# A change to a kernel

A Trainium2 kernel in raw Bass. Each change is traced through the code before it is run; then its result is given, and at the end why.

## The kernel

This version passes the check below. Parts that the changes do not touch are left out, as marked.

~~~python
import numpy as np
import concourse.bass as bass
from concourse import mybir
from contextlib import ExitStack
F32 = mybir.dt.float32
ALU = mybir.AluOpType
ACT = mybir.ActivationFunctionType
AX = mybir.AxisListType
P = 128
D = 256
KD = D // P
NB = 4
CTX = 192
EPS = 1e-5
START = 1
NPRE = 64
S0 = 512
T = NPRE + S0
# ... lines 19 to 22 left out
KI = DI // P
DS = 16
# ... lines 25 to 27 left out
EDGE = 2.0 ** -11
NBC = 2 * DS
# ... lines 30 to 36 left out
A_DTB = A_CB + KI
A_LOG = A_DTB + KI
A_COLS = A_LOG + KI * DS
B_OUT = 0
B_D = B_OUT + KI * D
B_COLS = B_D + KI
NXZ = 2 * KI
HK = KI // 2
HC = HK * T
NJ = 2 * DS
NDA = 4
NUH = 6
SLOT = [j % 6 for j in range(12)] + [j % 5 for j in range(NJ - 12)]
# ... lines 50 to 67 stand in the diff
    if isinstance(n, int):
        return prep * min(n + 1, NU) + end * max(n - 1, 0)
    return prep * (n + 1) + end * (n - 1)
def mamba_stack(nc, hT, IDENT, wa, wb, x_t, ctx_t, pre_w, ones, fin_norm):
    ctx = ExitStack()
    with ctx:
        def sb(name, shape, d=F32):
            return ctx.enter_context(nc.sbuf_tensor(name, shape, d))
        def sem(name):
            return ctx.enter_context(nc.semaphore(name))
        steps = []
        def step(name):
            steps.append(sem(name))
            return steps[-1]
        WA = sb("WA", [P, A_COLS])
# ... lines 83 to 85 left out
        EPSC = sb("EPSC", [P, 1])
        HN = sb("HN", [P, KD, T])
        RSTD = sb("RSTD", [P, T])
        XPAD = sb("XPAD", [P, KI, PAD + T])
        E = XPAD[:, :, 0:T]
        LG = sb("LG", [P, KI, T])
        XS = sb("XS", [P, 2 * KI * T])
        ZS = sb("ZS", [P, 2 * KI * T])
        DT = sb("DT", [P, 2 * KI * T])
        DTX = sb("DTX", [P, 2 * KI * T])
        NEGA = sb("NEGA", [P, 2 * KI * DS])
        ALOG = sb("ALOG", [P, KI * DS])
        BCF = sb("BCF", [NXP, T])
        BC = sb("BC", [P, NBB, 2, T])
        bc_rows = nc.dram_tensor("bc_rows", (2, NBC * T), F32, kind="Internal").ap()
# ... lines 101 to 107 left out
        s_wa = sem("s_wa")
# ... lines 109 to 112 left out
        s_full = step("s_full")
        s_free = step("s_free")
        s_sq = step("s_sq")
        s_rstd = step("s_rstd")
        s_hn = step("s_hn")
        s_xi = step("s_xi")
        s_z = step("s_z")
        s_conv = step("s_conv")
        s_xs = step("s_xs")
        s_bcf = step("s_bcf")
# ... lines 123 to 128 stand in the diff
        s_scan = step("s_scan")
        s_hc = step("s_hc")
        s_y = step("s_y")
        s_gate = step("s_gate")
        s_add = step("s_add")
        s_oc = step("s_oc")
        s_yv = step("s_yv")
        s_tail = step("s_tail")
        s_dv = step("s_dv")
        s_ac = step("s_ac")
# ... lines 139 to 151 left out
        with nc.Block() as block:
            @block.sync
            def _(sp):
                for s in steps:
                    sp.sem_inc(s, START)
        with nc.Block() as block:
            @block.sync
            def _(sp):
                sp.dma_start(ONES[:, :], ones).then_inc(s_const, 16)
                sp.dma_start(FIN[:, :], fin_norm).then_inc(s_const, 16)
                sp.dma_start(hT[:, :, :].rearrange("p k (b t) -> p k b t", t=T)[:, 0, :, NPRE:T],
                             x_t[:, 0, :, :]).then_inc(s_h, 16)
                sp.dma_start(hT[:, :, :].rearrange("p k (b t) -> p k b t", t=T)[:, 1, :, NPRE:T],
                             x_t[:, 1, :, :]).then_inc(s_h, 16)
                sp.dma_start(XS[:, 0:2 * NB * NPRE], ctx_t).then_inc(s_h, 16)
                sp.dma_start(ZS[:, 0:2 * 2 * D], pre_w).then_inc(s_h, 16)
                def layer(w, n):
                    return w[bass.ds(n // NB, 1), :, :].rearrange("o p c -> (o p) c")
                def load_a(n):
                    if not isinstance(n, int) or n:
                        sp.wait_ge(s_dt, START + n)
                    sp.dma_start(WA[:, :], layer(wa, n)).then_inc(s_wa, 16)
                def load_b(n):
                    if not isinstance(n, int) or n:
                        sp.wait_ge(s_tail, START + n)
                    sp.dma_start(WB[:, :], layer(wb, n)).then_inc(s_wb, 16)
                def load_state(n, s):
                    if s >= NBB or not isinstance(n, int) or n:
                        sp.wait_ge(s_hc, START + n * NJ + 2 * (s - NBB + 1))
                    row = bc_rows[bass.ds(n % 2, 1), 2 * s * T:(2 * s + 2) * T]
                    sp.dma_start(BC[:, s % NBB, :, :].rearrange("p a t -> p (a t)"),
                                 row.broadcast_to([P, 2 * T])).then_inc(s_bc[s % NBB], 16)
                def store_rows(n):
                    sp.wait_ge(s_bcf, START + n + 1)
                    sp.dma_start(bc_rows[bass.ds(n % 2, 1), :].rearrange("o (r t) -> (o r) t", t=T),
                                 BCF[0:NBC, :]).then_inc(s_rows, 16)
                    sp.wait_ge(s_rows, 16 * n + 16)
                def body(n, scan, prep, end):
                    if not scan:
                        if prep:
# ... lines 192 to 198 left out
                    for s in range(NBB, DS):
                        load_state(n, s)
                        if s == 12 and end:
                            load_b(n)
                    if prep:
# ... lines 204 to 208 left out
                windows(sp, body, NU - 2)
            @block.tensor
            def _(pe):
                pe.wait_ge(s_const, 32)
                pe.wait_ge(s_h, 64)
                ctx_in = XS[:, 0:2 * NB * NPRE].rearrange("p (k n) -> p k n", k=2)
# ... lines 215 to 222 left out
                mid = LG[:, 0:2, 0:256]
# ... lines 224 to 232 left out
                def body(n, scan, prep, end):
                    uses, base = window_uses(prep, end), before(n, N_PREP, N_END)
                    par = n % 2
                    nxt = n + 1
                    npar = nxt % 2
                    done = [0]
                    def use(kind, i):
                        assert uses[done[0]] == (kind, i)
                        if scan or end or done[0]:
# ... lines 242 to 249 left out
                    def prep_step(kind, i):
                        use(kind, i)
                        if kind == "ms":
                            pe.wait_ge(s_sq, START + nxt + 1)
                            for k in range(KD):
                                mm = halves(P, ONES[:, :], cut(HN[:, k, :]), k == 0, k == KD - 1)
                        if kind == "xz":
                            if i == 0:
                                pe.wait_ge(s_wa, 16 * nxt + 16)
                                pe.wait_ge(s_hn, START + nxt + 1)
                            for k in range(KD):
                                mm = halves(P, w_in[:, k, i * P:(i + 1) * P], cut(HN[:, k, :]), k == 0, k == KD - 1)
                        if kind == "xp":
                            pe.wait_ge(s_xs, START + nxt + 1)
                            for k in range(KI):
                                mm = halves(NXP, w_xp[:, k, :],
                                            lambda a, k=k: XS[:, bass.ds(npar * (KI * T) + k * T + a * HT, HT)],
                                            k == 0, k == KI - 1)
                        if kind == "dt":
                            if i == 0:
                                pe.wait_ge(s_bcf, START + nxt + 1)
                            mm = halves(P, w_dto[:, i * P:(i + 1) * P], cut(BCF[NBC:NXP, :]), True, True)
                        mm.then_inc(s_full, 1)
                    def add_up(s, h, first_of):
                        j = 2 * s + h
                        pe.wait_ge(s_hc, START + first_of * NJ + j + 1)
                        for a, b in YSEG:
                            mm = pe.matmul(Y[:, h * YHALF + a:h * YHALF + b], IDENT[:, :], UH[:, SLOT[j], a:b],
                                           start=(s == 0), stop=(s == DS - 1))
                        mm.then_inc(s_y, 1)
                    def project(m):
                        use("O", m)
                        if m == 0:
                            pe.wait_ge(s_yv, START + n)
                            pe.wait_ge(s_wb, 16 * n)
                        for k in range(KI):
                            mm = halves(P, w_out[:, k, m * P:(m + 1) * P], cut(LG[:, k, :]), k == 0, k == KI - 1)
                        mm.then_inc(s_full, 1)
                    for s in range(DS):
# ... lines 289 to 306 stand in the diff
                    pe.wait_ge(s_sq, START + NU + b + 1)
                    pe.wait_ge(s_free, START + ALL + b)
                    for k in range(KD):
                        for a in range(2):
                            mm = pe.matmul(PAIR[:, a, 0:256], ONES[:, :], HN[:, k, a * 256:(a + 1) * 256], start=(k == 0), stop=(k == KD - 1))
                    mm.then_inc(s_full, 1)
            @block.scalar
            def _(act):
                links = [0]
                act.preload_act_table_set("silu_and_others")
                for m in range(KD):
                    act.wait_ge(s_pmm, START + m + 1)
                    act.activation(LG[:, m, 0:256], Y[:, 512 * m:512 * m + 256], ACT.Silu).then_inc(s_pact, 1)
                hv = hT[:, :, :].rearrange("p k (b t) -> p k b t", t=T)
                act.wait_ge(s_pmm, START + 2 * KD)
                for m in range(KD):
                    act.activation(hv[:, m, :, 0:NPRE],
                                   Y[:, 1024 + 512 * m:1024 + 512 * m + 256].rearrange("p (b t) -> p b t", b=NB),
                                   ACT.Copy).then_inc(s_pact, 1)
                act.preload_act_table_set("natural_log_exp_and_others")
                def body(n, scan, prep, end):
                    uses, base = window_uses(prep, end), before(n, N_PREP, N_END)
                    par = n % 2
                    nxt = n + 1
# ... lines 331 to 337 stand in the diff
                        ins.then_inc(s_ac, 1)
                        if wait:
                            act.wait_ge(s_ac, START + nxt * k0 + step[0])
                    def full(kind, i):
                        act.wait_ge(s_full, START + base + uses.index((kind, i)) + 1)
                    def squares():
                        if end:
                            act.wait_ge(s_tail, START + n - 1)
                        if not scan:
                            act.wait_ge(s_pact, START + 2 * KD)
                            act.wait_ge(s_h, 64)
                        act.activation(HN[:, :, :], hT[:, :, bass.ds(hb, T)], ACT.Square).then_inc(s_sq, 1)
                    def prep_read(kind, i):
                        full(kind, i)
                        if kind == "ms":
                            own(act.activation(half(RSTD[:, :]), pair, ACT.Ln, bias=EPSC[:, 0:1]))
                            act.sem_inc(s_free, 1)
                            act.activation(RSTD[:, :], RSTD[:, :], ACT.Exp, scale=-0.5).then_inc(s_rstd, 1)
                        if kind == "xz" and i < KI:
                            act.activation(half(XPAD[:, i, PAD:PAD + T]), pair, ACT.Copy).then_inc(s_xi, 1)
                            act.wait_ge(s_xi, START + nxt * KI + i + 1)
                            act.sem_inc(s_free, 1)
                        if kind == "xz" and i >= KI:
                            if i == KI and end:
                                act.wait_ge(s_yv, START + n)
                            act.activation(half(ZS[:, bass.ds(off + (i - KI) * T, T)]), pair, ACT.Copy).then_inc(s_z, 1)
                            act.wait_ge(s_z, START + nxt * KI + i - KI + 1)
                            act.sem_inc(s_free, 1)
                        if kind == "xp":
                            if scan:
                                act.wait_ge(s_rows, 16 * nxt)
                            act.activation(half(BCF[:, :]), PAIR[0:NXP, :, 0:HT], ACT.Copy).then_inc(s_bcf, 1)
                            act.wait_ge(s_bcf, START + nxt + 1)
                            act.sem_inc(s_free, 1)
                        if kind == "dt":
                            if i == 0:
                                act.wait_ge(s_conv, START + nxt * KI + KI)
                            bias = WA[:, A_DTB + i:A_DTB + i + 1]
# ... lines 376 to 388 stand in the diff
                        own(act.activation(XS[:, bass.ds(off, KI * T)], XS[:, bass.ds(off, KI * T)], ACT.Silu), wait=False)
                        own(act.activation(ZS[:, bass.ds(off, KI * T)], ZS[:, bass.ds(off, KI * T)], ACT.Silu))
                        act.sem_inc(s_xs, 1)
                        act.preload_act_table_set("natural_log_exp_and_others")
                    def decay(s, h):
                        j = 2 * s + h
                        if j >= NDA or end:
                            act.wait_ge(s_scan, START + n * NJ + j - NDA + 1)
                        for c in range(HK):
                            cc = h * HK + c
                            ins = act.activation(DA[:, j % NDA, c * T + 1:(c + 1) * T],
# ... lines 400 to 408 stand in the diff
                            act.wait_ge(s_add, START + (n - 1) * KD + m)
                        elif prep:
                            act.wait_ge(s_hn, START + n + 2)
                        act.activation(half(RSTD[:, :]), pair, ACT.Copy).then_inc(s_oc, 1)
                        act.wait_ge(s_oc, START + (n - 1) * KD + m + 1)
# ... lines 414 to 435 stand in the diff
                for b in range(NB):
                    act.wait_ge(s_tail, START + NU)
                    if b:
                        act.wait_ge(s_fin, START + b)
                    act.activation(HN[:, :, 0:S0], hT[:, :, b * T + NPRE:(b + 1) * T], ACT.Square).then_inc(s_sq, 1)
                    act.wait_ge(s_full, START + ALL + b + 1)
                    act.activation(RSTD[:, 0:S0].rearrange("p (a n) -> p a n", a=2), PAIR[:, :, 0:256], ACT.Ln,
                                   bias=EPSC[:, 0:1]).then_inc(s_free, 1)
                    act.wait_ge(s_free, START + ALL + b + 1)
                    act.activation(RSTD[:, 0:S0], RSTD[:, 0:S0], ACT.Exp, scale=-0.5).then_inc(s_rstd, 1)
            @block.gpsimd
            def _(pool):
                pool.memset(EPSC[:, :], EPS).then_inc(s_zero, 1)
                pool.memset(DA[:, :, :], 0.0).then_inc(s_zero, 1)
                def body(n, scan, prep, end):
                    if not scan:
                        return
                    for j in range(NJ):
                        pool.wait_ge(s_scan, START + n * NJ + j + 1)
                        h = UH[:, SLOT[j], :].rearrange("p (c t) -> p c t", c=HK)
                        pool.tensor_tensor(h, h, BC[:, (j // 2) % NBB, 1, :].unsqueeze(1).broadcast_to([P, HK, T]),
                                           ALU.mult).then_inc(s_hc, 1)
                windows(pool, body)
            @block.vector
            def _(dve):
                def body(n, scan, prep, end):
                    par = n % 2
                    nxt = n + 1
                    npar = nxt % 2
                    off = npar * (KI * T)
                    eoff = off
                    hb = (nxt % NB) * T
# ... lines 468 to 470 left out
                    def own(ins):
                        step[0] += 1
                        ins.then_inc(s_dv, 1)
                        dve.wait_ge(s_dv, START + start + step[0])
                    def norm():
                        dve.wait_ge(s_rstd, START + nxt + 1)
                        dve.wait_ge(s_wa, 16 * nxt + 16)
                        for k in range(KD):
                            ins = dve.scalar_tensor_tensor(out=HN[:, k, :], in0=hT[:, k, bass.ds(hb, T)],
                                                           scalar=WA[:, A_NORM + k:A_NORM + k + 1],
                                                           in1=RSTD[:, :], op0=ALU.mult, op1=ALU.mult)
                        ins.then_inc(s_hn, 1)
                    def conv(c):
                        if c == 0:
                            own(dve.memset(XPAD[:, :, 0:PAD], 0.0))
                        dve.wait_ge(s_xi, START + nxt * KI + c + 1)
                        dst = XS[:, bass.ds(off + c * T, T)]
                        w = WA[:, A_CONV + c * DC:A_CONV + (c + 1) * DC]
                        own(dve.tensor_scalar(dst, XPAD[:, c, 0:T], w[:, 0:1], WA[:, A_CB + c:A_CB + c + 1], ALU.mult, ALU.add))
                        for j in range(1, DC):
                            ins = dve.scalar_tensor_tensor(out=dst, in0=XPAD[:, c, j:j + T], scalar=w[:, j:j + 1],
                                                           in1=dst, op0=ALU.mult, op1=ALU.add)
# ... lines 493 to 514 stand in the diff
                            dve.wait_ge(s_bc[s % NBB], 16 * (n * (DS // NBB) + s // NBB + 1))
                        if BEFORE[j] >= 0 or end:
                            dve.wait_ge(s_y, START + n * NJ + BEFORE[j] + 1)
                        u = UH[:, SLOT[j], :].rearrange("p (c t) -> p c t", c=HK)
                        x = DTX[:, bass.ds(par * (KI * T) + (j % 2) * HC, HC)].rearrange("p (c t) -> p c t", c=HK)
                        dve.tensor_tensor(u, x, BC[:, (j // 2) % NBB, 0, :].unsqueeze(1).broadcast_to([P, HK, T]),
                                          ALU.mult).then_inc(s_u, 1)
                    def recur(j):
                        dve.wait_ge(s_u, START + n * NJ + j + 1)
                        dve.wait_ge(s_da, START + n * NJ + j + 1)
                        dve.tensor_tensor_scan(UH[:, SLOT[j], :], DA[:, j % NDA, :], UH[:, SLOT[j], :], 0.0,
                                               ALU.mult, ALU.add).then_inc(s_scan, 1)
                    def gate():
                        dve.wait_ge(s_y, START + n * NJ)
                        dve.wait_ge(s_wb, 16 * n)
                        for c in range(KI):
                            y = (c // HK) * YHALF + (c % HK) * T
                            own(dve.scalar_tensor_tensor(out=LG[:, c, :], in0=XS[:, bass.ds(eoff + c * T, T)],
                                                         scalar=WB[:, B_D + c:B_D + c + 1], in1=Y[:, y:y + T],
                                                         op0=ALU.mult, op1=ALU.add))
                        dve.sem_inc(s_gate, 1)
                        dve.tensor_tensor(LG[:, :, :], LG[:, :, :],
                                          ZS[:, bass.ds(eoff, KI * T)].rearrange("p (c t) -> p c t", c=KI),
                                          ALU.mult).then_inc(s_yv, 1)
                    def add(m):
                        dve.wait_ge(s_oc, START + (n - 1) * KD + m + 1)
                        h = hT[:, m, bass.ds(((n - 1) % NB) * T, T)]
                        dve.tensor_tensor(h, h, RSTD[:, :], ALU.add).then_inc(s_add, 1)
                        dve.wait_ge(s_add, START + (n - 1) * KD + m + 1)
                        if m == KD - 1:
                            dve.sem_inc(s_tail, 1)
                    if scan:
                        dve.wait_ge(s_dt, START + n + 1)
# ... lines 548 to 558 stand in the diff
                            gate()
                        if end and s in (4, 6):
# ... lines 561 to 568 stand in the diff
                    dve.wait_ge(s_rstd, START + NU + b + 1)
                    for k in range(KD):
                        ins = dve.scalar_tensor_tensor(out=hT[:, k, b * T + NPRE:(b + 1) * T], in0=hT[:, k, b * T + NPRE:(b + 1) * T],
                                                       scalar=FIN[:, k:k + 1], in1=RSTD[:, 0:S0], op0=ALU.mult, op1=ALU.mult)
                    ins.then_inc(s_fin, 1)
CTX_C = CTX
NT = 3
NH = 16
HD = 64
HP = NH // 2
SC = 64
FF = 1024
KF = FF // P
# ... lines 582 to 586 left out
V_BK = V_BQ + 2 * HP
V_BV = V_BK + 2 * HP
V_BO = V_BV + 2 * HP
V_BF = V_BO + 2 * KD
# ... lines 591 to 596 left out
def transformer_layers(nc, hT, IDENT, vecs, whp, wo, wff, ctx_t, ones, out):
    ctx = ExitStack()
    with ctx:
# ... lines 600 to 604 left out
        def step(name):
            steps.append(sem(name))
            return steps[-1]
        ONES = sb("ONES2", [P, P])
        EPSC = sb("EPSC2", [P, 1])
        VEC = sb("VEC", [P, V_COLS])
# ... lines 611 to 683 left out
        s_ac = step("t_scalar_steps")
        s_out = sem("t_out_stored")
        XADD = 3 * NB * KD
        with nc.Block() as block:
            @block.sync
            def _(sp):
                for s in steps:
                    sp.sem_inc(s, START)
        with nc.Block() as block:
            @block.sync
            def _(sp):
                sp.dma_start(ONES[:, :], ones).then_inc(s_const, 16)
                sp.dma_start(CTX[:, :, :], ctx_t.rearrange("p (k n) -> p k n", k=KD)).then_inc(s_const, 16)
                def pair(l, cross, h2, sub, first):
                    if not first:
                        sp.wait_ge(s_whpu, START + l * 2 * HP + cross * HP + h2 * 2 + sub - 1)
                    sp.dma_start(WHP[:, sub, :],
                                 whp[bass.ds(l * 2 * HP + cross * HP + h2 * 2 + sub, 1), :, :].rearrange("o p c -> (o p) c")
                                 ).then_inc(s_whp[sub], 16)
                def layer(l, first):
                    if not first:
                        sp.wait_ge(s_x, START + l * XADD)
                    sp.dma_start(VEC[:, :], vecs[bass.ds(l, 1), :, :].rearrange("o p c -> (o p) c")).then_inc(s_vec, 16)
# ... lines 707 to 709 left out
                    sp.dma_start(WFF[:, :], wff[bass.ds(l, 1), :, :].rearrange("o p c -> (o p) c")).then_inc(s_wff, 16)
                    with sp.Fori(1 if first else 0, 2 * HP // 2) as h2:
# ... lines 712 to 714 left out
                with sp.Fori(1, NT) as l:
                    layer(l, False)
                sp.wait_ge(s_x, START + NT * XADD)
                sp.dma_start(out[:, 0, :, :], xv[:, 0, :, :]).then_inc(s_out, 16)
                sp.dma_start(out[:, 1, :, :], xv[:, 1, :, :]).then_inc(s_out, 16)
                sp.wait_ge(s_out, 32)
            @block.gpsimd
            def _(pool):
# ... lines 723 to 725 left out
                def load_wo(n):
                    pool.dma_start(WO[:, :], wo[bass.ds(n, 1), :, :].rearrange("o p c -> (o p) c")).then_inc(s_wo, 16)
# ... lines 728 to 735 left out
            def _(pe):
# ... lines 737 to 748 left out
                def self_body(l, h2, sub, b):
                    it = l * HP * NB + h2 * 2 * NB + sub * NB + b
                    w = wq[sub]
                    for j in range(3):
# ... lines 753 to 759 left out
                        for k in range(KD):
                            mm = pe.matmul(PS[:, 6 + j % 2, :], w[:, k, j * P:(j + 1) * P], HN[:, k, bass.ds(b * S0, S0)],
# ... lines 762 to 862 left out
                def project(l, cross):
                    pe.wait_ge(s_wo, 16 * (2 * l + cross + 1))
                    if cross:
                        pe.wait_ge(s_ca, START + (l + 1) * HP * NB)
                    else:
                        pe.wait_ge(s_at, START + (l + 1) * HP * NB)
                    for b in range(NB):
                        for m in range(KD):
                            for h in range(HP):
                                mm = pe.matmul(PS[:, 2 * b + m, :], wo_s[:, h, m * P:(m + 1) * P],
                                               ATT[:, (h * NB + b) * S0:(h * NB + b + 1) * S0], start=(h == 0), stop=(h == HP - 1))
                            mm.then_inc(s_op, 1)
                def feed_forward(l):
                    with pe.Fori(0, NB) as b:
                        it = l * NB + b
                        def first(f):
# ... lines 879 to 884 left out
                            for g in range(2):
                                for k in range(KD):
                                    mm = pe.matmul(PS[:, 2 * (f % 2) + g, :], w1[:, k, g * FF + f * P:g * FF + (f + 1) * P],
                                                   HN[:, k, bass.ds(b * S0, S0)], start=(k == 0), stop=(k == KD - 1))
# ... lines 889 to 905 left out
                with pe.Fori(0, NT) as l:
# ... lines 907 to 911 left out
                    project(l, 0)
                    norm_all(l, 1)
                    pairs(lambda h2, sub: cross_pair(l, h2, sub))
                    project(l, 1)
# ... lines 916 to 918 left out
            def _(act):
                act.wait_ge(s_zero, START + 3)
                def norm_all(l, w):
# ... lines 922 to 925 left out
                    for b in range(NB):
                        act.wait_ge(s_var, START + n + b + 1)
                        act.activation(LRS[:, b, :], PS[:, 4 + b, :], ACT.Ln, bias=EPSC[:, 0:1]).then_inc(s_ac, 1)
                        act.wait_ge(s_ac, START + n + b + 1)
                        act.activation(LRS[:, b, :], LRS[:, b, :], ACT.Exp, scale=-0.5).then_inc(s_rstd, 1)
                def self_body(l, h2, sub, b):
# ... lines 932 to 934 left out
                    act.activation(QK[:, 1, :], PS[:, 7, :], ACT.Identity, bias=VEC[:, bass.ds(V_BK + hp, 1)]).then_inc(s_kv, 1)
                    act.wait_ge(s_pj, START + 3 * it + 3)
                    act.activation(QK[:, 2, :], PS[:, 6, :], ACT.Identity, bias=VEC[:, bass.ds(V_BV + hp, 1)]).then_inc(s_kv, 1)
                    for i in range(NI):
                        if i == 1:
                            act.wait_ge(s_vt, START + it + 1)
                            act.activation(VN[:, :, :], PS[:, 7, :].rearrange("p (t m) -> p t m", t=QT), ACT.Copy).then_inc(s_vn, 1)
                        act.wait_ge(s_mx, START + it * NI + i + 1)
                        act.wait_ge(s_tp, START + (it * NI + i - 2 if i >= 3 else it * NI))
                        act.activation(PB[:, i % 3, :], PS[:, i % 3, :], ACT.Exp, bias=STAT[:, 0, i:i + 1],
                                       accum_out=STAT[:, 1, i:i + 1]).then_inc(s_p, 1)
                def cross_pair(l, h2, sub):
# ... lines 947 to 949 left out
                    for j in range(2):
                        r = slice(j * HD, (j + 1) * HD)
                        ins = act.activation(KB[r, :, r], PS[r, 7, 0:NB * SC].rearrange("p (b m) -> p b m", b=NB), ACT.Identity,
                                             bias=VEC[r, bass.ds(V_BK + HP + hp, 1)])
                    ins.then_inc(s_ck, 1)
                    for j in range(2):
                        r, c = slice(j * HD, (j + 1) * HD), slice(j * HD, (j + 1) * HD)
                        ins = act.activation(VB[r, :, c], PS[r, 6, :].rearrange("p (b m) -> p b m", b=NB)[:, :, c], ACT.Copy)
                    ins.then_inc(s_cv, 1)
                    def exps(b):
                        act.wait_ge(s_cx, START + it * NB + b + 1)
                        act.activation(PB[:, b % 2, :], PB[:, b % 2, :], ACT.Exp).then_inc(s_ce, 1)
                    def turned(b):
# ... lines 963 to 965 left out
                        act.activation(PT[:, b % 2, :], PS[:, 4 + b % 2, :], ACT.Copy).then_inc(s_ctr, 1)
                    def output(b):
                        act.wait_ge(s_co, START + it * NB + b + 1)
                        act.activation(ATT[:, bass.ds(hp * (NB * S0) + b * S0, S0)], PS[:, 6 + b % 2, :], ACT.Identity,
                                       bias=VEC[:, bass.ds(V_BV + HP + hp, 1)]).then_inc(s_ca, 1)
# ... lines 971 to 977 left out
                def feed_forward(l):
                    with act.Fori(0, NB) as b:
                        it = l * NB + b
                        for f in range(KF):
                            act.wait_ge(s_fa, START + it * KF + f + 1)
                            act.wait_ge(s_fm, START + (it * KF + f - 1 if f >= 2 else it * KF))
                            act.activation(GE[:, f % 2, :], PS[:, 2 * (f % 2) + 1, :], ACT.Gelu,
                                           bias=VEC[:, V_BF + KF + f:V_BF + KF + f + 1]).then_inc(s_fg, 1)
# ... lines 986 to 999 left out
            def _(dve):
# ... lines 1001 to 1003 left out
                def norm_all(l, w):
# ... lines 1005 to 1008 left out
                    for b in range(NB):
                        dve.wait_ge(s_mean, START + n + b + 1)
                        for k in range(KD):
                            ins = dve.tensor_tensor(HN[:, k, b * S0:(b + 1) * S0], xv[:, k, b, :], PS[:, b, :], ALU.subtract)
                        ins.then_inc(s_cent, 1)
                    step = 0
                    for b in range(NB):
                        dve.wait_ge(s_rstd, START + n + b + 1)
                        for k in range(KD):
                            v = HN[:, k, b * S0:(b + 1) * S0]
                            c = V_LNG + w * KD + k
                            dve.scalar_tensor_tensor(out=v, in0=v, scalar=VEC[:, c:c + 1], in1=LRS[:, b, :],
                                                     op0=ALU.mult, op1=ALU.mult).then_inc(s_dv, 1)
                            step += 1
                        for k in range(KD):
# ... lines 1024 to 1026 left out
                            ins = dve.tensor_scalar(v, v, VEC[:, c:c + 1], None, ALU.add)
                        ins.then_inc(s_hn, 1)
                    assert step == K_NORM
                def self_body(l, h2, sub, b):
# ... lines 1031 to 1034 left out
                    dve.tensor_scalar(QK[:, 0, :], PS[:, 6, :], VEC[:, bass.ds(V_BQ + hp, 1)], VEC[:, V_SCALE:V_SCALE + 1],
                                      ALU.add, ALU.mult).then_inc(s_q, 1)
# ... lines 1037 to 1050 left out
                    dve.tensor_tensor(OV[:, :, :].rearrange("p t (j d) -> p (t j) d", j=2),
                                      PS[:, 5, :].rearrange("p (i d) -> p i d", i=NI),
                                      STAT[:, 2, :].unsqueeze(2).broadcast_to([P, NI, HD]), ALU.mult).then_inc(s_ov, 1)
                    dve.wait_ge(s_ot, START + it + 1)
                    dve.tensor_copy(ATT[:, bass.ds(hp * (NB * S0) + b * S0, S0)], PS[:, 6, :]).then_inc(s_at, 1)
                def cross_pair(l, h2, sub):
# ... lines 1057 to 1060 left out
                    def own(ins):
                        step[0] += 1
                        ins.then_inc(s_dv, 1)
                        dve.wait_ge(s_dv, START + start + step[0])
                    def query(b):
# ... lines 1066 to 1068 left out
                        dve.tensor_scalar(QC[:, b % 2, :], PS[:, b % 2, :], VEC[:, bass.ds(V_BQ + HP + hp, 1)],
                                          VEC[:, V_SCALE:V_SCALE + 1], ALU.add, ALU.mult).then_inc(s_cqr, 1)
                    def items(ap):
                        return ap.rearrange("p (i d) -> p i d", i=NI)
                    def shift(b):
# ... lines 1074 to 1077 left out
                        own(dve.tensor_reduce(st, items(PS[:, 2 + b % 2, :]), AX.X, ALU.max))
                        dve.tensor_tensor(items(PB[:, b % 2, :]), items(PS[:, 2 + b % 2, :]),
                                          st.unsqueeze(2).broadcast_to([P, NI, HD]), ALU.subtract).then_inc(s_cx, 1)
                    def normalise(b):
                        dve.wait_ge(s_ce, START + it * NB + b + 1)
                        s, r = STAT[:, 3 * (b % 2) + 1, :], STAT[:, 3 * (b % 2) + 2, :]
                        own(dve.tensor_reduce(s, items(PB[:, b % 2, :]), AX.X, ALU.add))
                        own(dve.reciprocal(r, s))
                        own(dve.tensor_tensor(items(PB[:, b % 2, :]), items(PB[:, b % 2, :]),
                                              r.unsqueeze(2).broadcast_to([P, NI, HD]), ALU.mult))
                        dve.sem_inc(s_cp, 1)
# ... lines 1089 to 1096 left out
                def add(l, w):
                    for b in range(NB):
                        for m in range(KD):
                            dve.wait_ge(s_op, START + (2 * l + w) * NB * KD + b * KD + m + 1)
                            c = V_BO + w * KD + m
                            dve.scalar_tensor_tensor(out=xv[:, m, b, :], in0=PS[:, 2 * b + m, :], scalar=VEC[:, c:c + 1],
                                                     in1=xv[:, m, b, :], op0=ALU.add, op1=ALU.add).then_inc(s_x, 1)
                def feed_forward(l):
                    with dve.Fori(0, NB) as b:
                        it = l * NB + b
                        for f in range(KF):
# ... lines 1108 to 1111 left out
                            dve.scalar_tensor_tensor(out=GG[:, f % 2, :], in0=PS[:, 2 * (f % 2), :],
                                                     scalar=VEC[:, V_BF + f:V_BF + f + 1], in1=GE[:, f % 2, :],
                                                     op0=ALU.add, op1=ALU.mult).then_inc(s_fm, 1)
                        dve.wait_ge(s_fo, START + it + 1)
                        for m in range(KD):
                            xb = hT[:, m, bass.ds(b * T + NPRE, S0)]
                            dve.scalar_tensor_tensor(out=xb, in0=PS[:, 4 + m, :], scalar=VEC[:, V_BE + m:V_BE + m + 1],
                                                     in1=xb, op0=ALU.add, op1=ALU.add).then_inc(s_x, 1)
                with dve.Fori(0, NT) as l:
# ... lines 1121 to 1125 left out
                    add(l, 0)
# ... lines 1127 to 1130 left out
                    add(l, 1)
                    norm_all(l, 2)
                    feed_forward(l)
def build(nc, a, out):
    ctx = ExitStack()
    with ctx:
# ... lines 1137 to 1139 left out
        with nc.Block() as block:
            @block.sync
            def _(sp):
                sp.dma_start(IDENT[:, :], a["ident"]).then_inc(s_id, 16)
                sp.wait_ge(s_id, 16)
# ... lines 1145 to 1155 left out
def _mamba_arrays(w):
    wa, wb = [], []
    for l in range(NL):
        xp = w["x_proj_w"][l]
        bc = xp[DR:].reshape(2, DS, DI).transpose(1, 0, 2).reshape(NBC, DI)
        wa.append(np.concatenate([
            _chunks(w["in_proj_w"][l].T), _chunks(np.concatenate([bc, xp[:DR]]).T),
# ... lines 1163 to 1166 left out
def _layer_arrays(kw):
# ... lines 1168 to 1170 left out
    layers.append(dict(
# ... lines 1172 to 1177 left out
        scale=(D // NH) ** -0.5))
    h = lambda n: kw["L2_xattn_" + n]
    layers.append(dict(
# ... lines 1181 to 1183 left out
        scale=HD ** -0.5))
    f = lambda n: kw["L3_xattn_" + n]
    layers.append(dict(
# ... lines 1187 to 1189 left out
        w2=f("ff_w2"), b2=f("ff_b2"), scale=HD ** -0.5))
    vecs, whp, wo, wff = [], [], [], []
    for a in layers:
        cols = a["gains"] + a["shifts"] + [a["qkv_b"][c][x] for x in range(3) for c in range(2)] + a["o_b"] + [a["b1"], a["b2"]]
        vecs.append(np.concatenate([_chunks(c) for c in cols] + [np.full((P, 1), a["scale"], np.float32)], axis=1))
# ... lines 1195 to 1200 left out
def kernel(**inputs):
# ... lines 1202 to 1218 left out
    aps = {n: nc.dram_tensor(n, a.shape, mybir.dt.from_np(a.dtype), kind="ExternalInput").ap() for n, a in arrays.items()}
    out = nc.dram_tensor("y_t", (P, KD, NB, S0), F32, kind="ExternalOutput").ap()
# ... lines 1221 to 1224 left out
~~~

## The check

Each version is built for the chip and then run in the instruction-level simulator with its race detector on. The run must end, and the outputs must be finite and agree with the reference within bounds. A version can fail by a data race, a semaphore race, a deadlock, NaN or inf, wrong values, a read of memory that it has not written, or a refusal by the build. The simulator fills memory that was never written with NaN and refuses most reads of bytes that still belong to an earlier tile.

## Change 1, to the kernel above

~~~diff
--- before.py
+++ after.py
@@ -50,18 +50,15 @@
 BEFORE = [max(i for i in range(-NJ, j) if SLOT[i % NJ] == SLOT[j]) for j in range(NJ)]
 YSEG = [(0, 512), (512, 1024), (1024, HC)]
 YHALF = 1536
-PREP_SLOTS = ([(0, ("ms", 0))] + [(2 + m // 2, ("xz", m)) for m in range(NXZ)]
-              + [(10, ("xp", 0))] + [(10, ("dt", 0))] + [(11, ("dt", c)) for c in range(1, KI)])
+PREP_SLOTS = ([(0, ("ms", 0)), (2, ("xz", 0))] + [(1 + m, ("xz", m)) for m in range(1, NXZ)]
+              + [(10, ("xp", 0))] + [(11 + c // 2, ("dt", c)) for c in range(KI)])
 END_SLOTS = [(3, ("O", 0)), (5, ("O", 1))]
+SOFTPLUS = {(12, 1): (0, False), (13, 0): (0, True), (13, 1): (KD, False), (14, 0): (KD, True)}
 NBB = 4
 def window_uses(prep, end):
-    uses = []
-    for s in range(DS):
-        if prep:
-            uses += [u for at, u in PREP_SLOTS if at == s]
-        if end:
-            uses += [u for at, u in END_SLOTS if at == s]
-    return uses
+    return [u for s in range(DS) for u in slot_uses(s, prep, end)]
+def slot_uses(s, prep, end):
+    return ([u for at, u in PREP_SLOTS if at == s and prep] + [u for at, u in END_SLOTS if at == s and end])
 N_PREP = len(PREP_SLOTS)
 N_END = len(END_SLOTS)
 def before(n, prep, end):
@@ -123,6 +120,7 @@
         s_rows = sem("s_rows")
         s_bc = [sem("s_bc%d" % i) for i in range(NBB)]
         s_sp = step("s_sp")
+        s_nega = step("s_nega")
         s_dt = step("s_dt")
         s_da = step("s_da")
         s_u = step("s_u")
@@ -289,18 +287,16 @@
                         if end and s == 0:
                             for h in range(2):
                                 add_up(DS - 1, h, n - 1)
-                        if prep:
-                            for at, u in PREP_SLOTS:
-                                if at == s:
-                                    prep_step(*u)
-                        if end:
-                            for at, (_, m) in END_SLOTS:
-                                if at == s:
-                                    project(m)
-                        if scan and s:
-                            if s == 1 and end:
-                                pe.wait_ge(s_gate, START + n)
-                            for h in range(2):
+                        slot = slot_uses(s, prep, end)
+                        if scan and s == 1 and end:
+                            pe.wait_ge(s_gate, START + n)
+                        for h in range(2):
+                            for kind, i in slot[0:1] if h == 0 else slot[1:]:
+                                if kind == "O":
+                                    project(i)
+                                else:
+                                    prep_step(kind, i)
+                            if scan and s:
                                 add_up(s - 1, h, n)
                 windows(pe, body)
                 for b in range(NB):
@@ -331,7 +327,7 @@
                     npar = nxt % 2
                     off = npar * (KI * T)
                     hb = (nxt % NB) * T
-                    k0 = 9
+                    k0 = 10
                     step = [0]
                     def own(ins, wait=True):
                         step[0] += 1
@@ -376,13 +372,16 @@
                             act.activation(half(DT[:, bass.ds(off + i * T, T)]), pair, ACT.Relu, bias=bias)
                             own(act.activation(E[:, i, :].rearrange("p (a n) -> p a n", a=2), pair, ACT.Abs, bias=bias))
                             act.sem_inc(s_free, 1)
+                            if i % 2:
+                                two = slice(i - 1, i + 1)
+                                own(act.activation(E[:, two, :], E[:, two, :], ACT.Exp, scale=-1.0))
+                                if end and i == 1:
+                                    act.wait_ge(s_tail, START + n)
+                                act.activation(LG[:, two, :], E[:, two, :], ACT.Ln, bias=1.0).then_inc(s_sp, 1)
                             if i == KI - 1:
-                                own(act.activation(E[:, :, :], E[:, :, :], ACT.Exp, scale=-1.0))
-                                if end:
-                                    act.wait_ge(s_tail, START + n)
                                 own(act.activation(ALOG[:, :], WA[:, A_LOG:A_COLS], ACT.Exp))
-                                act.activation(NEGA[:, bass.ds(npar * (KI * DS), KI * DS)], ALOG[:, :], ACT.Copy, scale=-1.0)
-                                act.activation(LG[:, :, :], E[:, :, :], ACT.Ln, bias=1.0).then_inc(s_sp, 1)
+                                act.activation(NEGA[:, bass.ds(npar * (KI * DS), KI * DS)], ALOG[:, :], ACT.Copy,
+                                               scale=-1.0).then_inc(s_nega, 1)
                     def silus():
                         act.preload_act_table_set("silu_and_others")
                         act.wait_ge(s_conv, START + (nxt + 1) * KI)
@@ -400,9 +399,6 @@
                                                  DT[:, bass.ds(par * (KI * T) + cc * T + 1, T - 1)], ACT.Exp,
                                                  scale=NEGA[:, bass.ds(par * (KI * DS) + cc * DS + s, 1)])
                         ins.then_inc(s_da, 1)
-                    def state(s):
-                        for h in range(2):
-                            decay(s, h)
                     def out_copy(m):
                         full("O", m)
                         if m:
@@ -414,22 +410,23 @@
                         act.sem_inc(s_free, 1)
                     if scan:
                         act.wait_ge(s_dt, START + n + 1)
-                        state(0)
+                        act.wait_ge(s_nega, START + n + 1)
+                        decay(0, 0)
+                        decay(0, 1)
                     for s in range(DS):
-                        if scan and s + 1 < DS:
-                            state(s + 1)
                         if prep and s == 0:
                             squares()
                         if prep and s == 9:
                             silus()
-                        if prep:
-                            for at, u in PREP_SLOTS:
-                                if at == s:
-                                    prep_read(*u)
-                        if end:
-                            for at, (_, m) in END_SLOTS:
-                                if at == s:
-                                    out_copy(m)
+                        slot = slot_uses(s, prep, end)
+                        for h in range(2):
+                            if scan and s + 1 < DS:
+                                decay(s + 1, h)
+                            for kind, i in slot[0:1] if h == 0 else slot[1:]:
+                                if kind == "O":
+                                    out_copy(i)
+                                else:
+                                    prep_read(kind, i)
                     assert not prep or step[0] == k0, step
                 act.wait_ge(s_zero, START + 2)
                 windows(act, body)
@@ -493,22 +490,24 @@
                             if j < DC - 1:
                                 own(ins)
                         ins.then_inc(s_conv, 1)
-                    def softplus(k):
-                        if k == 0:
-                            dve.wait_ge(s_sp, START + nxt + 1)
+                    def softplus(k, part_two):
+                        if not part_two:
+                            dve.wait_ge(s_sp, START + nxt * (KI // KD) + k // KD + 1)
                         o = off + k * T
                         dt = DT[:, bass.ds(o, KD * T)].rearrange("p (c t) -> p c t", c=KD)
                         e, ln, part = E[:, k:k + KD, :], LG[:, k:k + KD, :], HN[:, :, :]
-                        own(dve.tensor_scalar(part, e, -0.5, 1.0, ALU.mult, ALU.add))
-                        own(dve.tensor_tensor(part, part, e, ALU.mult))
-                        own(dve.scalar_tensor_tensor(out=part, in0=e, scalar=EDGE, in1=part, op0=ALU.is_lt, op1=ALU.mult))
-                        own(dve.scalar_tensor_tensor(out=ln, in0=e, scalar=EDGE, in1=ln, op0=ALU.is_ge, op1=ALU.mult))
-                        own(dve.tensor_tensor(dt, dt, part, ALU.add))
-                        own(dve.tensor_tensor(dt, dt, ln, ALU.add))
-                        own(dve.tensor_tensor(DTX[:, bass.ds(o, KD * T)], DT[:, bass.ds(o, KD * T)],
-                                              XS[:, bass.ds(o, KD * T)], ALU.mult))
-                        if k:
-                            dve.sem_inc(s_dt, 1)
+                        if not part_two:
+                            own(dve.tensor_scalar(part, e, -0.5, 1.0, ALU.mult, ALU.add))
+                            own(dve.tensor_tensor(part, part, e, ALU.mult))
+                            own(dve.scalar_tensor_tensor(out=part, in0=e, scalar=EDGE, in1=part, op0=ALU.is_lt, op1=ALU.mult))
+                        else:
+                            own(dve.scalar_tensor_tensor(out=ln, in0=e, scalar=EDGE, in1=ln, op0=ALU.is_ge, op1=ALU.mult))
+                            own(dve.tensor_tensor(dt, dt, part, ALU.add))
+                            own(dve.tensor_tensor(dt, dt, ln, ALU.add))
+                            own(dve.tensor_tensor(DTX[:, bass.ds(o, KD * T)], DT[:, bass.ds(o, KD * T)],
+                                                  XS[:, bass.ds(o, KD * T)], ALU.mult))
+                            if k:
+                                dve.sem_inc(s_dt, 1)
                     def drive(j):
                         if j % 2 == 0:
                             s = j // 2
@@ -548,11 +547,13 @@
                         drive(0)
                         drive(1)
                     for s in range(DS):
-                        if scan:
-                            for j in (2 * s, 2 * s + 1):
-                                if j + 2 < NJ:
-                                    drive(j + 2)
-                                recur(j)
+                        for h in range(2):
+                            if scan:
+                                if s + 1 < DS:
+                                    drive(2 * s + h + 2)
+                                recur(2 * s + h)
+                            if prep and (s, h) in SOFTPLUS:
+                                softplus(*SOFTPLUS[s, h])
                         if prep and s == 1:
                             norm()
                         if end and s == 1:
@@ -561,8 +562,6 @@
                             add((s - 4) // 2)
                         if prep and 5 <= s < 5 + KI:
                             conv(s - 5)
-                        if prep and s in (13, 14):
-                            softplus(KD * (s - 13))
                     assert step[0] == (k_end if end else 0) + (k_prep if prep else 0), step
                 windows(dve, body)
                 for b in range(NB):
~~~

### Trace

1. The diff, in order.
 - PREP_SLOTS, END_SLOTS, `slot_uses` and SOFTPLUS move the uses of PAIR between slots.
 - A new semaphore `s_nega` is created through `step`.
 - PE now interleaves one use per half slot with `add_up`.
 - ACT: `k0` goes from 9 to 10. The `dt` branch does Exp and Ln per chunk pair, so `s_sp` counts twice per unit, and ALOG and NEGA move after the last Ln.
 - ACT's window waits on `s_nega` and interleaves decays with reads.
 - DVE splits `softplus` in two parts and places them by (s, h).

2. Slot counts. The value of KI is not printed, but YSEG ends at HC with YHALF 1536, and SOFTPLUS covers k = 0 and KD = 2. This fits KI = 4, with T = 576 and HC = 1152.
 - The uses are: s=0 ms; 2 xz0, xz1; 3 xz2, O0; 4 xz3; 5 xz4, O1; 6 xz5; 7 xz6; 8 xz7; 10 xp; 11 dt0, dt1; 12 dt2, dt3.
 - No slot holds more than two, so `slot[0:1]` and `slot[1:]` cover all 14 + 2 uses.
 - PE and ACT both walk them in the order of `window_uses`, so `assert uses[done[0]] == (kind, i)` holds.

3. Is `k0 = 10` right? The ACT `own` calls are ms 1, silus 2, Abs 4, Exp 2 (i = 1 and 3) and ALOG 1, which total 10. DVE's `softplus` still issues 3 + 4 `own` calls for each k, 14 in all, so its step count is unchanged.

4. Could the new interleaving deadlock?
 - s=2: `drive(6)` needs s_y for j=0, given by PE at s=1. xz0 waits `s_hn`, from `norm()` at DVE s=1. DVE's s=1 recurrences use decays from ACT slot 0.
 - s=5: `drive(13)` follows slot 3's earlier user j=9, so it needs `add_up(4,1)`, which stands behind O1. O1 needs ACT's free of xz4, behind `decay(6,0)`, which waits for scan 8 from DVE s=4. `s_yv` comes from s=1. It closes.
 - s=12: `drive(27)` follows j=22, so it needs `add_up(11,0)`, behind dt2. dt2 needs the free of dt1 in ACT slot 11, behind `decay(12,1)`, which needs scan 21 from DVE s=10.
 - DVE (12,1) then waits for the first `s_sp`, from ACT slot 11. DVE (13,1) waits for the second, from slot 12 behind `decay(13,1)`, which needs scan 23.
 No cycle appears.

5. Buffers of the split softplus.
 - E pair 0:2 is read by Exp after `own` on both Abs, and by Ln after `own` on Exp.
 - LG: at i == 1 ACT waits `s_tail, START + n`, so O0 and O1 have been projected and added before LG is overwritten. The second pair comes later in ACT's program.
 - HN as `part`: xz7 has been read by PE before dt can fill, so the write at (12,1) is safe. It is live from (12,1) to (13,0), and only `drive`/`recur` lie between, which use UH, DA, DTX and BC.
 - DVE's waits are `nxt*2 + 1` for k=0 and `nxt*2 + 2` for k=2, matching two increments per unit.
 - DT's Relu precedes the Ln that increments `s_sp` on ACT's queue; the Trainium skill calls that queue strict FIFO.

6. NEGA. `decay` reads NEGA as its scale. The old `s_sp`, attached after NEGA, covered it through `s_dt`. The new code has `act.wait_ge(s_nega, START + n + 1)` before `decay(0, 0)`, and the NEGA copy carries `.then_inc(s_nega, 1)` once per unit. That read is ordered.

7. What else did the old order protect? ALOG reads `WA[:, A_LOG:A_COLS]`. Formerly that Exp was finished by its `own` before the Ln that raised `s_sp`. DVE waited on `s_sp`, then raised `s_dt`, and `load_a` overwrites WA after `sp.wait_ge(s_dt, START + n)`. Now the Ln of pair 2:4 raises `s_sp` first, and the WA read follows. Does anything still put the read before `s_dt`?

8. In a scan window, yes. `softplus(KD, True)` runs at (14,0), after `recur(28)`. That waits `s_da` for j=28, raised by `decay(14,0)` in ACT slot 13. ALOG's `own` wait in slot 12 precedes it, so the WA read is complete before `s_dt`.

9. In the prologue window (scan false, n = -1, nxt = 0) `recur` is skipped, and `decay` too.
 - ACT slot 12, dt3: Abs, Exp, Ln (`s_sp` = START + 2), then ALOG Exp reading WA, then NEGA.
 - DVE: (13,1) waits only `s_sp >= START + 2`, runs three `own` ops, then four at (14,0), and raises `s_dt` to START + 1. Its `own` waits are on `s_dv`, its own counter. It never waits on `s_nega` or `s_ac`.
 - SP: `load_a(1)` waits `s_dt >= START + 1` and issues the DMA over all of WA, A_LOG columns included.
 No increment caused by the ALOG Exp lies on this chain.

10. Could an earlier wait on SP's queue order it? The lines placing `load_a(1)` are left out. It must precede the later state loads of window 0: `norm` at DVE s=1 needs `s_wa` 32, while `load_state(0, 8)` waits for `s_hc` of ten products, the last of whose scans come after that `norm`. The printed waits that can precede it are `s_bcf`, `s_rows` and few `s_hc`.
 - `s_bcf` is raised at xp, before dt.
 - A wait on `s_hc` of window 0 would order it, since window 0's decays follow `s_nega`. `load_state(0, 0..3)` waits for nothing, as n is the integer 0 and s < NBB.
 With `load_a(1)` ahead of `load_state(0, 4)`, only `s_dt` guards WA. SP's code is not in the diff, so no wait on `s_nega` was added there.

11. In time, the Exp covers KI * DS = 64 columns while DVE runs seven ops over 1152, so the values would probably be right. Still, the DMA's write and ACT's read of WA are unordered by any semaphore, and different engines are not synchronised otherwise.

12. Forecast. Counts, slots, buffers of the pairs and NEGA hold, and no deadlock shows. The fault met first is the prologue's WA read by ALOG against `load_a(1)`, a write-after-read with no ordering. The remaining doubt is the unseen placement of `load_a(1)` and whether the detector flags accesses far apart in time. A data race is the expected result.

Verdict before the run: it fails with a data race (chance of passing: 35 in 100).

### Result

The version failed with a data race.

~~~text
RaceCondition: Single-core race (core 0)
WRITE(WA) without proper synchronization with prior op READ(WA) which is Activation instruction #31, but this WRITE is only synchronized with Activation instructions through #30. The current op is SDMA packets on HWDGE queue of SP (qSPDynamicHW) engines 0,1,2,3,4,5,6,7,8,9,10,11,12,13,14,15 (#14 on engine 0).
Prior Instruction I-1364 : ACT Activation out=[dt.float32@ALOG_set:[[64, 128], [1, 64]]] in=[dt.float32@WA_set+2778:[[2842, 128], [1, 64]], 0, 1, 0] func=ActivationFunctionType.Exp  update:S[s_ac]++1
Current Instruction I-129 :  SP DMACopy wait:S[s_dt]>=2 out=[dt.float32@WA_set:[[2842, 128], [1, 2842]]] in=[dt.float32@mamba_a_set:[[2842, 128], [1, 2842]]] queue=qSPDynamicHW mode=Copy oob_is_err=True cce_op=AluOpType.bypass single_packet=False ant_dge_precooked=True  update:S[s_wa]+=16
~~~

## Trying a fix

Step 9 found this: Activation instruction #31 is the `ALOG` Exp reading `WA`; SP's DMA waits for `s_dt` >= 2, START + 1, which reaches Activation only through #30, the last Ln. The repair here finishes that read before this Ln raises `s_sp`.

~~~diff
--- before.py
+++ after.py
@@ -375,4 +375,6 @@
                             if i % 2:
                                 two = slice(i - 1, i + 1)
+                                if i == KI - 1:
+                                    own(act.activation(ALOG[:, :], WA[:, A_LOG:A_COLS], ACT.Exp))
                                 own(act.activation(E[:, two, :], E[:, two, :], ACT.Exp, scale=-1.0))
                                 if end and i == 1:
@@ -380,5 +382,4 @@
                                 act.activation(LG[:, two, :], E[:, two, :], ACT.Ln, bias=1.0).then_inc(s_sp, 1)
                             if i == KI - 1:
-                                own(act.activation(ALOG[:, :], WA[:, A_LOG:A_COLS], ACT.Exp))
                                 act.activation(NEGA[:, bass.ds(npar * (KI * DS), KI * DS)], ALOG[:, :], ACT.Copy,
                                                scale=-1.0).then_inc(s_nega, 1)
~~~

The `s_ac` wait of the moved Exp now precedes the last Ln, so `s_sp`, then `s_dt`, then the `WA` load all follow the read. The `own` calls still total 10, `NEGA` still follows a finished `ALOG`, and `s_nega` guards its readers. No new cross-engine wait arises. What remains is a hidden fault in the split softplus or interleaving, or in left-out lines; the traced orders make that the smaller risk. Chance of passing: 86 in 100.

The patched version passed the check.

The run confirms the order the patch supplies: the `ALOG` read of `WA` now ends before the last Ln raises `s_sp`, so `s_dt` implies it. It does not test a chip, as the patched version was not run on one. The patch supplies this order in every window, though by step 8 only the prologue window lacked it. It gives up only the change's placing of the `ALOG` Exp after that Ln; the last pair's Exp and Ln now wait for it.

## Why change 1 failed

The deciding rule comes from the message: a DMA write must be ordered after an earlier engine's read of the same bytes.

Before the change the `ALOG` Exp and its `own` wait on `s_ac` came ahead of the single Ln carrying `s_sp`, so `s_dt` implied that the read was over.

Harm on a chip is unclear (not run): the Exp directly follows the Ln while seven vector operations precede the DMA, so late reading is unlikely, but the Trainium skill's architecture overview calls unsynchronised access a real hazard.

The trace in hindsight. Step 9 decided it, after step 7 raised the question.

Step 4 is false where it says "follows slot 3's earlier user j=9, so it needs `add_up(4,1)`". `SLOT[13]` is (13 - 12) % 5 = 1, whose earlier user is j=7, so `drive(13)` needs `add_up(3,1)`, which PE runs at s=4, before O1. The real dependency is looser, and the finding of no deadlock is unaffected, as the pass of the patched version bears out.

Step 10 rested on left-out lines for where `load_a(1)` stands; the message settles that no earlier wait on SP's queue covered the read. Step 1 is false where it lists END_SLOTS and SOFTPLUS among what moves the uses of PAIR: the diff leaves the END_SLOTS line unchanged, and SOFTPLUS places DVE's `softplus` parts, not uses of PAIR. Step 2's guess KI = 4 is borne out by the 64 columns of `ALOG` with DS = 16. The result also settles step 12's doubt about the detector.

To carry over. When a producer's completion signal is moved earlier or split, list every read and write that used to precede it on that engine, and check each buffer that is refilled or read behind that signal, including in the first window, where the loop's other waits are absent.
